# A change to a kernel

A Trainium2 kernel in raw Bass. Each change is traced through the code before it is run; then its result is given, and at the end why.

## The inputs

The reference program's inputs, by name, type and shape:

~~~text
x: float32 [2, 1024, 256]
cond_1024: float32 [2, 256]
L0_cond_Wx: float32 [256, 256]
L0_cond_Wh: float32 [256, 256]
L0_cond_b: float32 [256]
L0_ffn_shared_w1: float32 [1024, 256]
L0_ffn_shared_w2: float32 [256, 1024]
L0_ffn_experts_w1: float32 [8, 1024, 256]
L0_ffn_experts_w2: float32 [8, 256, 1024]
L0_ffn_gate_w: float32 [8, 256]
~~~

## The kernel

This version passes the check below. Parts that the changes do not touch are left out, as marked.

~~~python
from contextlib import ExitStack
import numpy as np
import concourse.bass as bass
from concourse import mybir
F32 = mybir.dt.float32
F16 = mybir.dt.float16
BF16 = mybir.dt.bfloat16
U32 = mybir.dt.uint32
ALU = mybir.AluOpType
ACT = mybir.ActivationFunctionType
AX = mybir.AxisListType
P = 128
B, T, D = 2, 1024, 256
HID = 1024
E = 8
SHARED = 0
TOP = 2
K = D // P
Q = HID // P
NTOK = B * T
C = P // B
L = T // C
COLS = C * B
EXACT_ROUNDS = 2
SPECULATIVE_ROUNDS = 1 + EXACT_ROUNDS
TOLERANCE = 2.0 ** -18
EXPECTED_SAME = P * K * (COLS - B)
TILES = NTOK // P
SLOT_TILES = (TOP * NTOK + E * (P - 1)) // P
COMMON_TILES = SLOT_TILES // 4 * 4 + 1
ALL_TILES = TILES + SLOT_TILES
ROW = D + 2
BANK = 512
HALVES = HID // BANK
TPB = BANK // P
WCOLS = K * HID + Q * D
MATRIX = WCOLS // 2
CHUNK = BANK
CHUNKS = WCOLS // CHUNK
FFNS = E + 1
EXPONENT = 14
STATE_SCALE = float(2 ** EXPONENT)
LEAST_MAX = 2.0 ** -40
EXPONENT_MASK = 0x7F800000
SCALE_BITS = float((EXPONENT + 2 * 127) << 23)
UP_UNSCALE = 2.0 ** (-2 * EXPONENT)
HIDDEN_SCALE = 1.0 / D
DOWN_UNSCALE = D * 2.0 ** (-2 * EXPONENT)
RING = 4
SORT_FROM = RING
SORT_TILES = TILES // 2
EARLY_CHUNKS = 4 * CHUNKS
BOUND_BATCHES = ((0, 2), (2, 3), (3, 4), (4, 6), (6, FFNS))
FOUND_BY_DVE = BOUND_BATCHES[0][1]
FOUND_LATE = BOUND_BATCHES[-1][0]
FIND_TILES = 6
FINDS = (FFNS - FOUND_LATE) * CHUNKS // FIND_TILES
def build(nc, x_cols, x_rows, h0_cols, wx, wh, bias, weights, gate_cols, out):
    ctx = ExitStack()
    with ctx:
        def sb(name, shape, dt=F32):
            return ctx.enter_context(nc.sbuf_tensor(name, shape, dt))
        def sem(name):
            return ctx.enter_context(nc.semaphore(name))
        sorted_rows = nc.dram_tensor("sorted_rows", [SLOT_TILES * P, ROW], F32).ap()
        w_slots = sb("w_slots", [P, FFNS * CHUNKS + 1, CHUNK])
        w_split = w_slots[:].rearrange("p s c -> p (s c)").bitcast(F16)
        chunk_bound = sb("chunk_bound", [P, FFNS, CHUNKS])
        chunk_bound_all = sb("chunk_bound_all", [P, FFNS, CHUNKS])
        bound = sb("bound", [P, FFNS, 2])
        magnitudes = sb("magnitudes", [P, CHUNK], BF16)
        w_pow = sb("w_pow", [P, FFNS, 2])
        w_scale = sb("w_scale", [P, FFNS, 2])
        ffn_scales = sb("ffn_scales", [P, 3, FFNS])
        tile_scales = sb("tile_scales", [P, ALL_TILES, 3])
        states = sb("states", [P, K, L + 1, COLS])
        space = sb("space", [P, 2 * K * NTOK])
        xT = space[:, 0:K * NTOK].rearrange("p (k n) -> p k n", k=K)
        xproj = space[:, K * NTOK:2 * K * NTOK].rearrange("p (k n) -> p k n", k=K)
        recurrence_w = sb("recurrence_w", [P, 2, K, D])
        wx_sb, wh_sb = recurrence_w[:, 0], recurrence_w[:, 1]
        bias_sb = sb("bias_sb", [P, K])
        gate_sb = sb("gate_sb", [P, K, E])
        identity = sb("identity", [P, P])
        before = sb("before", [P, P])
        ones = sb("ones", [P, P])
        pad_row = sb("pad_row", [P, ROW])
        iota_e = sb("iota_e", [P, E])
        iota_full = sb("iota_full", [P, TILES])
        iota_tile = sb("iota_tile", [P, SLOT_TILES])
        token_no = sb("token_no", [P, TILES])
        same_count = sb("same_count", [P, 1])
        same_count_u = sb("same_count_u", [P, 1], U32)
        x_hi = sb("x_hi", [P, 2, K, P], F16)
        x_lo = sb("x_lo", [P, 2, K, P], F16)
        guess = x_hi
        wh_guess = x_lo[:].rearrange("p a k n -> p (a k n)").rearrange("p (k n) -> p k n", k=K)
        at = [0]
        def carve(*shape):
            n = int(np.prod(shape))
            v = space[:, at[0]:at[0] + n]
            at[0] += n
            assert at[0] <= 2 * K * NTOK
            if len(shape) == 1:
                return v
            if len(shape) == 2:
                return v.rearrange("p (a b) -> p a b", a=shape[0])
            return v.rearrange("p (a b c) -> p a b c", a=shape[0], b=shape[1])
        hr = carve(RING, TOP, ROW)
        hidden = carve(HID)
# ... lines 111 to 151 left out
        Z = [[ctx.enter_context(nc.psum_tensor(f"z{p}{m}", [P, BANK], F32)) for m in range(K)] for p in range(2)]
        TR = [ctx.enter_context(nc.psum_tensor(f"tr{h}", [P, BANK], F32)) for h in range(HALVES)]
        PY = ctx.enter_context(nc.psum_tensor("py", [P, BANK], F32))
        PX = ctx.enter_context(nc.psum_tensor("px", [P, BANK], F32))
        wx_in, wh_in, x_in = sem("wx_in"), sem("wh_in"), [sem(f"x_in{n}") for n in range(NTOK // BANK)]
        bias_in, h0_in, gate_in = sem("bias_in"), sem("h0_in"), sem("gate_in")
        w_in = [sem(f"w_in{f}") for f in range(FFNS)]
        bound_ok, found = sem("bound_ok"), sem("found")
        bound_all_ok, split_ok = sem("bound_all_ok"), sem("split_ok")
# ... lines 161 to 171 left out
        drift_counted, drift_summed, drift_known = sem("drift_counted"), sem("drift_summed"), sem("drift_known")
        guess_ok = sem("guess_ok")
        x_hi_general, x_lo_general, up_mm_general = (sem(n) for n in "x_hi_general x_lo_general up_mm_general".split())
        tiles_ok = sem("tiles_ok")
        logits_mm, gap_ok, exp_ok, picked_ok, prefix_mm, prefix_read, routed = (
# ... lines 177 to 188 left out
        GENERAL_ROUNDS = C - EXACT_ROUNDS
        def column(k, j):
            return states[:, k, bass.ds(j, 1), :].rearrange("p a n -> p (a n)")
        def weight(f, at, n, part):
            c, start = divmod(at, CHUNK)
            return w_split[:, bass.ds(f * (2 * WCOLS) + (2 * c + part) * CHUNK + start, n)]
        @block.sync
        def _(sp):
            sp.dma_start(wx_sb, wx).then_inc(wx_in, 16)
            for n in range(NTOK // BANK):
                sp.dma_start(xT[:, :, n * BANK:(n + 1) * BANK], x_cols[n]).then_inc(x_in[n], 16)
                if n == 0:
                    sp.dma_start(bias_sb[:], bias).then_inc(bias_in, 16)
            sp.dma_start(wh_sb, wh).then_inc(wh_in, 16)
            sp.dma_start(states[:, :, 0, 0:B], h0_cols).then_inc(h0_in, 16)
            sp.dma_start(gate_sb[:], gate_cols).then_inc(gate_in, 16)
            for f in range(FFNS):
                sp.dma_start(w_slots[:, f * CHUNKS + 1:(f + 1) * CHUNKS + 1].rearrange("p s c -> p (s c)"),
                             weights[f]).then_inc(w_in[f], 16)
            sp.wait_ge(pad_ok, 3)
# ... lines 209 to 214 left out
            def tile_of(dram, t):
                return dram[bass.ds(t, 1), :, :].rearrange("a p d -> (a p) d")
            for g in range(2):
                sp.dma_start(x_res[:, g], x_tiles[g]).then_inc(x_res_in[g], 16)
            def store(g, u, more):
                sp.wait_ge(summed, g + 1)
                sp.dma_start(tile_of(out_tiles, g), ys[:, u]).then_inc(stored[u], 16)
                if more:
                    sp.dma_start(x_res[:, u % 2], tile_of(x_tiles, g + 2)).then_inc(x_res_in[u % 2], 16)
# ... lines 224 to 227 left out
            def load(t, u, refill):
                if refill:
                    sp.wait_ge(xs_mm, t - RING + 1)
                    sp.sem_inc(sp_waited, 1)
                    sp.wait_ge(idx_ok, t - RING + 1)
                sp.dma_start(xs[:, u], tile_of(sorted_tiles, t)).then_inc(xs_in[u], 16)
# ... lines 234 to 248 left out
        def _(pool):
# ... lines 250 to 266 left out
            def waited(semaphore, value):
                pool.wait_ge(semaphore, value)
                pool.sem_inc(pool_waited, 1)
            def reduce_bounds(n):
                start, end = BOUND_BATCHES[n]
                if n == 0:
                    pool.wait_ge(bound_ok, 1)
                else:
                    pool.wait_ge(found, (end - FOUND_BY_DVE) * CHUNKS)
                nc.gpsimd.partition_all_reduce(chunk_bound_all[:, start:end].rearrange("p f c -> p (f c)"),
                                               chunk_bound[:, start:end].rearrange("p f c -> p (f c)"),
                                               P, bass.bass_isa.ReduceOp.max).then_inc(bound_all_ok, 1)
            for n in range(len(BOUND_BATCHES) - 1):
                reduce_bounds(n)
            pool.wait_ge(routed, 1)
            def sort(t, u):
                waited(row_ok, t + 1)
                nc.gpsimd.tensor_copy(hr[:, u, :, D:ROW], meta[:, bass.ds(t, 1)].rearrange("p a k c -> p (a k) c")).then_inc(row_copied, 1)
                nc.gpsimd.tensor_copy(slot_idx[:, u], slots_u[:, bass.ds(t, 1)].rearrange("p a k -> p (a k)")).then_inc(row_copied, 1)
                waited(row_copied, t * 2 + 2)
                for k in range(TOP):
                    nc.gpsimd.indirect_dma_start(
                        out=sorted_rows, out_offset=bass.IndirectOffsetOnAxis(slot_idx[:, u, k:k + 1], 0),
                        in_=hr[:, u, k], in_offset=None).then_inc(sorted_ok[u], 16)
            pool.wait_ge(padded, 16)
            for t in range(RING):
                sort(t, t)
            reduce_bounds(len(BOUND_BATCHES) - 1)
            with pool.Fori(1, TILES // RING) as i:
                for u in range(RING):
                    waited(sorted_ok[u], i * (16 * TOP))
                    sort(i * RING + u, u)
            pool.wait_ge(tiles_ok, 1)
            used = pool.value_load(used_u[0:1, 0:1], min_val=1, max_val=SLOT_TILES)
            def add(t, u):
                waited(idx_ok, t + 1)
                waited(y_ok, t + (TILES + 1))
                nc.gpsimd.indirect_dma_start(
                    out=out, out_offset=bass.IndirectOffsetOnAxis(token_idx[:, u:u + 1], 0),
                    in_=ys[:, u], in_offset=None, compute_op=ALU.add).then_inc(added, 16)
                waited(added, t * 16 + 16)
            pool.wait_ge(padded_out, 16)
            for u in range(RING):
                pool.wait_ge(stored[u], 16 * TILES // RING)
            with pool.Fori(0, SLOT_TILES // RING) as i:
                for u in range(RING):
                    add(i * RING + u, u)
            for t in range(SLOT_TILES // RING * RING, COMMON_TILES):
                add(t, t % RING)
            with pool.If(used > COMMON_TILES):
                for t in range(COMMON_TILES, SLOT_TILES):
                    add(t, t % RING)
        @block.vector
        def _(dve):
            links = [0]
            def link(instruction):
                links[0] += 1
                instruction.then_inc(chain, 1)
                dve.wait_ge(chain, links[0])
            nc.vector.memset(guess[:, 0, :, B:COLS], 0.0).then_inc(guess_ok, 1)
            dve.wait_ge(wh_in, 16)
            nc.vector.tensor_copy(wh_guess, wh_sb).then_inc(guess_ok, 1)
            dve.wait_ge(h0_in, 16)
            nc.vector.tensor_copy(guess[:, 0, :, 0:B], states[:, :, 0, 0:B]).then_inc(guess_ok, 1)
            def next_start(h, count, started, ends=states[:, :, L]):
                for k in range(K):
                    dve.wait_ge(h[k], count)
                nc.vector.tensor_copy(states[:, :, 0, B:COLS], ends[:, :, 0:COLS - B]).then_inc(started, 1)
            def find_largest(f):
                dve.wait_ge(w_in[f], 16)
                return nc.vector.tensor_reduce(chunk_bound[:, f], w_slots[:, f * CHUNKS + 1:(f + 1) * CHUNKS + 1],
                                               AX.X, ALU.max, apply_absolute_value=True)
            def find_scales(n):
                start, end = BOUND_BATCHES[n]
                dve.wait_ge(bound_all_ok, n + 1)
                flat = lambda v: v[:, start:end].rearrange("p f m -> p (f m)")
                link(nc.vector.tensor_reduce(flat(bound), chunk_bound_all[:, start:end].rearrange(
                    "p f (m s) -> p (f m) s", m=2), AX.X, ALU.max))
                link(nc.vector.tensor_scalar_max(flat(bound), flat(bound), LEAST_MAX))
                link(nc.vector.tensor_scalar(flat(w_pow).bitcast(U32), flat(bound).bitcast(U32),
                                             EXPONENT_MASK, None, ALU.bitwise_and))
                link(nc.vector.tensor_scalar(flat(w_scale).bitcast(U32), flat(w_pow).bitcast(U32),
                                             -1.0, SCALE_BITS, ALU.mult, ALU.add))
                nc.vector.tensor_scalar_mul(ffn_scales[:, 0, start:end], w_pow[:, start:end, 0], UP_UNSCALE)
                nc.vector.tensor_scalar_mul(ffn_scales[:, 1, start:end], w_scale[:, start:end, 0], HIDDEN_SCALE)
                link(nc.vector.scalar_tensor_tensor(ffn_scales[:, 2, start:end], w_pow[:, start:end, 0],
                                                    DOWN_UNSCALE, w_pow[:, start:end, 1], ALU.mult, ALU.mult))
            def split(c):
                f, m = c // CHUNKS, c % CHUNKS // (CHUNKS // 2)
                high, low = (w_split[:, (2 * c + part) * CHUNK:(2 * c + part + 1) * CHUNK] for part in range(2))
                scale = w_scale[:, f, m:m + 1]
                if c:
                    dve.wait_ge(split_ok, c)
                link(nc.vector.tensor_scalar(high, w_slots[:, c + 1], scale, None, ALU.mult))
                nc.vector.scalar_tensor_tensor(low, w_slots[:, c + 1], scale, high, ALU.mult, ALU.subtract).then_inc(split_ok, 1)
            def split_upto(end):
                for c in range(split_done[0], end):
                    split(c)
                split_done[0] = end
            split_done = [0]
            for f in range(FOUND_BY_DVE):
                last = find_largest(f)
            last.then_inc(bound_ok, 1)
            find_scales(0)
            link(nc.vector.tensor_copy(tile_scales[:, 0:TILES].rearrange("p t s -> p s t"),
                                       ffn_scales[:, :, 0:1].broadcast_to([P, 3, TILES])))
            split_upto(CHUNKS // 2)
            next_start(h_ok, L, start_ok, ends=guess[:, L % 2])
            split_upto(2 * CHUNKS)
            find_scales(1)
            split_upto(2 * CHUNKS + 3)
            next_start(h_ok, 2 * L, start_ok)
            find_scales(2)
            split_upto(EARLY_CHUNKS)
            def states_low(g, source, p, ready=x_hi_ok, done=x_lo_ok):
                dve.wait_ge(ready, g + 1)
                nc.vector.scalar_tensor_tensor(x_lo[:, p], source, STATE_SCALE, x_hi[:, p],
                                               ALU.mult, ALU.subtract).then_inc(done, 1)
            def shared_states(g):
                return states[:, :, bass.ds(g + 1, 1), :].rearrange("p k a n -> p k (a n)")
            for g in range(2):
                states_low(g, shared_states(g), g)
            for k in range(K):
                dve.wait_ge(h_ok[k], SPECULATIVE_ROUNDS * L)
            link(nc.vector.tensor_sub(drift, states[:, :, L, 0:COLS - B], states[:, :, 0, B:COLS]))
            link(nc.vector.tensor_mul(drift_ok, drift, drift))
            link(nc.vector.tensor_scalar(drift, drift_ok, TOLERANCE ** 2, None, ALU.is_le))
            nc.vector.tensor_reduce(same_count[:], drift, AX.XY, ALU.add).then_inc(drift_counted, 1)
            dve.wait_ge(drift_summed, 1)
            nc.vector.tensor_copy(same_count_u[:], PY[:, 0:1]).then_inc(drift_known, 1)
            dve.wait_ge(drift_known, 1)
            same = dve.value_load(same_count_u[0:1, 0:1], min_val=0, max_val=EXPECTED_SAME)
            with dve.If(same != EXPECTED_SAME):
                next_start(h_ok, SPECULATIVE_ROUNDS * L, start_ok_general)
                with dve.Fori(1, GENERAL_ROUNDS) as r:
                    next_start(h_ok_general, r * L, start_ok_general)
                for g in range(2):
                    states_low(g, shared_states(g), g, x_hi_general, x_lo_general)
            dve.engine_nop()
            def hidden_low(g):
                for h in range(HALVES):
                    dve.wait_ge(h_hi_ok, g * HALVES + (h + 1))
                    part = slice(h * TPB, (h + 1) * TPB)
                    nc.vector.scalar_tensor_tensor(
                        hT_lo[:, part].rearrange("p q n -> p (q n)"), TR[h][:],
                        tile_scales[:, bass.ds(g, 1), 1:2].rearrange("p a n -> p (a n)"),
                        hT_hi[:, part].rearrange("p q n -> p (q n)"), ALU.mult, ALU.subtract).then_inc(h_lo_ok, 1)
            def residual(g):
                u = g % RING
                dve.wait_ge(x_res_in[u % 2], 16 * (g // 2 + 1))
                dve.wait_ge(y_ok, g + 1)
                nc.vector.tensor_add(ys[:, u], ys[:, u], x_res[:, u % 2]).then_inc(summed, 1)
            def index(t, u, n, again):
                dve.wait_ge(xs_in[u], n)
                if again:
                    dve.wait_ge(added, (t - RING + 1) * 16)
                nc.vector.tensor_copy(token_idx[:, u:u + 1], xs[:, u, D:D + 1])
                nc.vector.tensor_mul(y_scale[:, u:u + 1], xs[:, u, D + 1:D + 2],
                                     tile_scales[:, bass.ds(t + TILES, 1), 2:3].rearrange("p a n -> p (a n)")).then_inc(idx_ok, 1)
            def route_gap():
                dve.wait_ge(logits_mm, 1)
                link(nc.vector.tensor_copy(logits, PX[:, 0:TILES * E].rearrange("p (t e) -> p t e", e=E)))
                for t in range(TILES):
                    last = nc.vector.max(best[:, t], logits[:, t])
                link(last)
                nc.vector.tensor_sub(gap, best[:, :, 1], best[:, :, 0]).then_inc(gap_ok, 1)
            def route_choice():
                for t in range(TILES):
                    last = nc.vector.max_index(best_at[:, t], best[:, t], logits[:, t])
# ... lines 436 to 448 left out
            def route_gates():
                dve.wait_ge(exp_ok, 1)
                link(nc.vector.tensor_scalar_add(denom, exp_gap, 1.0))
                link(nc.vector.reciprocal(meta[:, :, 0, 1], denom))
                nc.vector.tensor_mul(meta[:, :, 1, 1], exp_gap, meta[:, :, 0, 1])
                for k in range(TOP):
                    nc.vector.tensor_copy(meta[:, :, k, 0], token_no[:])
            def route_slots():
                dve.wait_ge(prefix_mm, 1)
                nc.vector.tensor_copy(earlier, PX[:, P:2 * P].rearrange("p (t e) -> p e t", e=E))
                prefix = nc.vector.tensor_copy(per_tile, PX[:, 2 * P:3 * P].rearrange("p (t e) -> p e t", e=E))
                prefix.then_inc(prefix_read, 1)
                dve.wait_ge(prefix_read, 1)
                flat = lambda v: v.rearrange("p e t -> p (e t)")
                link(nc.vector.tensor_tensor_scan(flat(running), flat(restart), flat(per_tile), 0.0, ALU.mult, ALU.add))
                link(nc.vector.tensor_tensor(filled, running[:, :, TILES - 1:TILES].broadcast_to([P, E, TILES]),
                                             iota_full[:].unsqueeze(1).broadcast_to([P, E, TILES]), ALU.is_gt))
                link(nc.vector.tensor_reduce(tiles_of, filled, AX.X, ALU.add))
                link(nc.vector.tensor_tensor_scan(tiles_upto, ones[:, 0:E], tiles_of, 0.0, ALU.mult, ALU.add))
                nc.vector.tensor_copy(used_u, tiles_upto[:, E - 1:E])
                nc.vector.tensor_tensor(ended, tiles_upto.unsqueeze(1).broadcast_to([P, SLOT_TILES, E]),
                                        iota_tile[:].unsqueeze(2).broadcast_to([P, SLOT_TILES, E]), ALU.is_le)
                link(nc.vector.tensor_sub(base, tiles_upto, tiles_of))
                link(nc.vector.tensor_scalar_mul(tiles_upto, base, float(P)))
                link(nc.vector.tensor_sub(slot_of, running, per_tile))
                link(nc.vector.tensor_add(slot_of, slot_of, earlier))
                link(nc.vector.tensor_add(slot_of, slot_of, tiles_upto.unsqueeze(2).broadcast_to([P, E, TILES])))
                for k in range(TOP):
                    last = nc.vector.tensor_mul(masked[:, k * TILES:(k + 1) * TILES], onehot[:, k], slot_of.rearrange("p e t -> p t e"))
                link(last)
                link(nc.vector.tensor_reduce(slots.rearrange("p k t -> p (k t)"), masked, AX.X, ALU.add))
                for k in range(TOP):
                    last = nc.vector.tensor_copy(slots_u[:, :, k], slots[:, k])
                last.then_inc(routed, 1)
            def route_tiles():
                link(nc.vector.tensor_reduce(expert_of, ended, AX.X, ALU.add))
                link(nc.vector.tensor_scalar_min(expert_of, expert_of, float(E - 1)))
                nc.vector.tensor_scalar_add(expert_u, expert_of, 1.0)
                link(nc.vector.tensor_tensor(is_expert, expert_of.unsqueeze(2).broadcast_to([P, SLOT_TILES, E]),
                                             iota_e[:].unsqueeze(1).broadcast_to([P, SLOT_TILES, E]), ALU.is_equal))
                for n in range(3):
                    link(nc.vector.tensor_mul(scale_parts, is_expert,
                                              ffn_scales[:, n, 1:FFNS].unsqueeze(1).broadcast_to([P, SLOT_TILES, E])))
                    last = nc.vector.tensor_reduce(tile_scales[:, TILES:ALL_TILES, n], scale_parts, AX.X, ALU.add)
                    if n < 2:
                        link(last)
                last.then_inc(tiles_ok, 1)
            route_gap()
            route_choice()
            for g in range(TILES):
                hidden_low(g)
                if g + 2 < TILES:
                    states_low(g + 2, shared_states(g + 2), g % 2)
                else:
                    states_low(g + 2, PX[:, 0:D].rearrange("p (k n) -> p k n", k=K), g % 2)
                if g >= 1:
                    residual(g - 1)
                if g == 0:
                    route_gates()
                elif g == 1:
                    route_slots()
                    find_scales(3)
                elif g == FIND_TILES:
                    find_scales(4)
                    route_tiles()
                elif g < TILES - 1:
                    done = g - 2 if g < FIND_TILES else g - 3
                    split_upto(EARLY_CHUNKS + -(-(FFNS * CHUNKS - EARLY_CHUNKS) * (done + 1) // (TILES - 4)))
            residual(TILES - 1)
            index(0, 0, 16, False)
            def expert(t, u, n, again, fetch=True, index_next=True):
                hidden_low(t + TILES)
                if fetch:
                    states_low(t + (TILES + 2), PX[:, 0:D].rearrange("p (k n) -> p k n", k=K), u % 2)
                if index_next:
                    index(t + 1, (u + 1) % RING, n, again)
            for t in range(RING):
                expert(t, t, 16 * ((t + 1) // RING + 1), t + 1 >= RING)
            with dve.Fori(1, SLOT_TILES // RING) as i:
                for u in range(RING):
                    expert(i * RING + u, u, i * 16 + 16 * ((u + 1) // RING + 1), True)
            for t in range(SLOT_TILES // RING * RING, COMMON_TILES):
                expert(t, t % RING, 16 * ((t + 1) // RING + 1), True, fetch=False, index_next=t + 1 < COMMON_TILES)
            used = dve.value_load(used_u[0:1, 0:1], min_val=1, max_val=SLOT_TILES)
            with dve.If(used > COMMON_TILES):
                t = COMMON_TILES
                index(t, t % RING, 16 * (t // RING + 1), True)
                states_low(t + 1 + TILES, PX[:, 0:D].rearrange("p (k n) -> p k n", k=K), (t + 1) % 2)
                for t in range(COMMON_TILES, SLOT_TILES):
                    expert(t, t % RING, 16 * ((t + 1) // RING + 1), True, fetch=False, index_next=t + 1 < SLOT_TILES)
        @block.scalar
        def _(act):
            act.wait_ge(bias_in, 16)
            for n in range(NTOK // BANK):
                for m in range(K):
                    act.wait_ge(xproj_mm, n * K + m + 1)
                    nc.scalar.activation(xproj[:, m, n * BANK:(n + 1) * BANK], Z[n % 2][m][:], ACT.Identity,
                                         bias=bias_sb[:, m:m + 1]).then_inc(xproj_ok, 1)
            def find_bound(c):
                nc.scalar.activation(magnitudes[:], w_slots[:, bass.ds(c + 1, 1), :].rearrange("p a c -> p (a c)"), ACT.Abs,
                                     accum_out=chunk_bound[:].rearrange("p f c -> p (f c)")[:, bass.ds(c, 1)]).then_inc(found, 1)
            def step_pair(z, h, r, i, find_at=None):
                for u in range(2):
                    for m in range(K):
                        act.wait_ge(z[m], i * 2 + (r * L + u + 1))
                        nc.scalar.activation(column(m, i * 2 + u + 1), Z[u][m][:, 0:COLS], ACT.Tanh).then_inc(h[m], 1)
                    if find_at is not None:
                        act.wait_ge(h[K - 1], i * 2 + (r * L + u + 1))
                        find_bound(i * 2 + (find_at + u))
            def shared_rows(g, u, done):
                nc.scalar.mul(x_hi[:, u % 2], states[:, :, bass.ds(g + 1, 1), :].rearrange("p k a n -> p k (a n)"),
                              STATE_SCALE).then_inc(done, 1)
            with act.Fori(0, L // 2) as i:
                for u in range(2):
                    for m in range(K):
                        act.wait_ge(z_mm[m], i * 2 + (u + 1))
                        nc.scalar.activation(guess[:, 1 - u, m], Z[u][m][:, 0:COLS], ACT.Tanh).then_inc(h_ok[m], 1)
            for r in range(1, SPECULATIVE_ROUNDS):
                find_at = (FOUND_BY_DVE - 2) * CHUNKS + r * L
                for half in range(2):
                    act.wait_ge(w_in[find_at // CHUNKS + half], 16)
                    final = r == SPECULATIVE_ROUNDS - 1 and half == 1
                    with act.Fori(half * L // 4, (half + 1) * L // 4 - final) as i:
                        step_pair(z_mm, h_ok, r, i, find_at)
            for k in range(K):
                act.wait_ge(h_ok[k], r * L + 2)
            for g in range(2):
                shared_rows(g, g, x_hi_ok)
            step_pair(z_mm, h_ok, r, L // 2 - 1, find_at)
            act.wait_ge(drift_known, 1)
            same = act.value_load(same_count_u[0:1, 0:1], min_val=0, max_val=EXPECTED_SAME)
            with act.If(same != EXPECTED_SAME):
                with act.Fori(0, GENERAL_ROUNDS) as r:
                    with act.Fori(0, L // 2) as i:
                        step_pair(z_mm_general, h_ok_general, r, i)
                for k in range(K):
                    act.wait_ge(h_ok_general[k], GENERAL_ROUNDS * L)
                for g in range(2):
                    shared_rows(g, g, x_hi_general)
                act.wait_ge(up_mm_general, HALVES)
            act.wait_ge(gap_ok, 1)
            nc.scalar.activation(exp_gap, gap, ACT.Exp).then_inc(exp_ok, 1)
            def tile_scale(g, n):
                return tile_scales[:, bass.ds(g, 1), n:n + 1].rearrange("p a n -> p (a n)")
            def silu(g, p):
                for h in range(HALVES):
                    act.wait_ge(up_mm, g * HALVES + (h + 1))
                    if h == 0 and not (isinstance(g, int) and g == 0):
                        act.wait_ge(tr_mm, g * HALVES)
                    act.sem_inc(act_waited, 1)
                    nc.scalar.activation(hidden[:, h * BANK:(h + 1) * BANK], Z[p][h][:], ACT.Silu,
                                         scale=tile_scale(g, 0)).then_inc(hidden_ok, 1)
            def transposed(g):
                for h in range(HALVES):
                    act.wait_ge(tr_mm, g * HALVES + (h + 1))
                    if h == 0 and not (isinstance(g, int) and g == 0):
                        act.wait_ge(down_mm, g)
                    act.sem_inc(act_waited, 1)
                    nc.scalar.mul(hT_hi[:, h * TPB:(h + 1) * TPB].rearrange("p q n -> p (q n)"), TR[h][:],
                                  tile_scale(g, 1)).then_inc(h_hi_ok, 1)
            def sorted_in(t, p):
                act.wait_ge(xs_mm, t + 1)
                nc.scalar.mul(x_hi[:, p].rearrange("p k n -> p (k n)"), PX[:, 0:D], STATE_SCALE).then_inc(x_hi_ok, 1)
            def free_ys(g, u, stores, adds):
                if stores is not None:
                    act.wait_ge(stored[u], stores)
                if adds is not None:
                    act.wait_ge(added, adds)
            def iteration(g, u, phase, silu_next=True, sort=None, fetch="shared", stores=None, adds=None, find=False):
                def sort_row(v):
                    t, s, again = sort
                    act.wait_ge(row_mm, t + (v + 1))
                    if again is not None:
                        act.wait_ge(sorted_ok[s + v], again)
                    nc.scalar.copy(hr[:, s + v, :, 0:D],
                                   PX[:, 0:D].unsqueeze(1).broadcast_to([P, TOP, D])).then_inc(row_ok, 1)
# ... lines 625 to 637 left out
                if find:
                    for c in range(FOUND_LATE * CHUNKS + g * FINDS, FOUND_LATE * CHUNKS + (g + 1) * FINDS):
                        act.wait_ge(w_in[c // CHUNKS], 16)
                        act.wait_ge(found, c - FOUND_BY_DVE * CHUNKS)
                        find_bound(c)
                act.wait_ge(down_mm, g + 1)
                free_ys(g, u, stores, adds)
                if phase == "shared":
                    nc.scalar.mul(ys[:, u], PY[:, 0:D], tile_scale(g, 2)).then_inc(y_ok, 1)
                else:
                    act.wait_ge(idx_ok, g - (TILES - 1))
                    nc.scalar.mul(ys[:, u], PY[:, 0:D], y_scale[:, u:u + 1]).then_inc(y_ok, 1)
# ... lines 650 to 653 left out
            for g in range(SORT_FROM, SORT_FROM + SORT_TILES):
                t = 2 * (g - SORT_FROM)
                u = g % RING
                iteration(g, u, "shared", sort=(t, t % RING, None if t < RING else 16 * TOP * (t // RING)),
                          stores=16 * (g // RING), find=g < FIND_TILES)
            act.wait_ge(tiles_ok, 1)
            for g in range(SORT_FROM + SORT_TILES, TILES):
                u = g % RING
                iteration(g, u, "shared", fetch="shared" if g + 2 < TILES else "sorted", stores=16 * (g // RING))
            for u in range(RING):
                iteration(TILES + u, u, "sorted", fetch="sorted", stores=16 * (TILES // RING))
            with act.Fori(1, SLOT_TILES // RING) as i:
                for u in range(RING):
                    iteration(i * RING + (TILES + u), u, "sorted", fetch="sorted", adds=i * (16 * RING) + 16 * (u + 1 - RING))
            def last_iteration(t, end):
                iteration(TILES + t, t % RING, "sorted", silu_next=t + 1 < end, fetch=None, adds=16 * (t - RING + 1))
            for t in range(SLOT_TILES // RING * RING, COMMON_TILES):
                last_iteration(t, COMMON_TILES)
# ... lines 672 to 678 left out
        def _(pe):
# ... lines 680 to 693 left out
            def inject(p, j):
                for m in range(K):
                    nc.tensor.matmul(Z[p][m][:, 0:COLS], identity[:], xproj[:, m, bass.ds(j * COLS, COLS)],
                                     start=True, stop=False)
            def router(start, end):
                for t in range(start, end):
                    for k in range(K):
                        last = nc.tensor.matmul(PX[:, t * E:(t + 1) * E], states[:, k, t + 1], gate_sb[:, k],
                                                start=k == 0, stop=k == K - 1)
                return last
            def up_half(p, f, h, done):
                for k in range(K):
                    for x, part in ((x_hi, 0), (x_hi, 1), (x_lo, 0)):
                        last = nc.tensor.matmul(Z[p][h][:], x[:, p, k], weight(f, k * HID + h * BANK, BANK, part),
                                                start=k == 0 and x is x_hi and part == 0,
                                                stop=k == K - 1 and x is x_lo)
                last.then_inc(done, 1)
            def pair(z, h, r, i, first, final, route=False, guessing=False):
                for u in range(2):
                    for k in range(K):
                        if not (first and u == 0):
                            pe.wait_ge(h[k], i * 2 + (r * L + u))
                        for m in range(K):
                            w, state = (wh_guess, guess[:, u, k]) if guessing else (wh_sb, column(k, i * 2 + u))
                            last = nc.tensor.matmul(Z[u][m][:, 0:COLS], w[:, k, m * P:(m + 1) * P], state,
                                                    start=False, stop=k == K - 1)
                            if k == K - 1:
                                last.then_inc(z[m], 1)
                    if not (final and u == 1):
                        inject(1 - u, i * 2 + u + 1)
                    if route and i * 2 + u:
                        router(i * 2 + u - 1, i * 2 + u)
            def round_(z, h, r, guessing=False):
                pair(z, h, r, 0, True, False, guessing=guessing)
                with pe.Fori(1, L // 2 - 1) as i:
                    pair(z, h, r, i, False, False, guessing=guessing)
                pair(z, h, r, L // 2 - 1, False, True, guessing=guessing)
            inject(0, 0)
            pe.wait_ge(guess_ok, 3)
            round_(z_mm, h_ok, 0, guessing=True)
            for r in range(1, SPECULATIVE_ROUNDS - 1):
                inject(0, 0)
                pe.wait_ge(start_ok, r)
                round_(z_mm, h_ok, r)
            pe.wait_ge(gate_in, 16)
            inject(0, 0)
            pe.wait_ge(start_ok, SPECULATIVE_ROUNDS - 1)
            for i in range(L // 2):
                pair(z_mm, h_ok, SPECULATIVE_ROUNDS - 1, i, i == 0, i == L // 2 - 1, route=True)
            pe.wait_ge(split_ok, CHUNKS)
            pe.wait_ge(x_hi_ok, 1)
            pe.wait_ge(x_lo_ok, 1)
            up_half(0, SHARED, 0, up_mm)
            pe.wait_ge(drift_counted, 1)
            pe.wait_ge(consts, 6)
            nc.tensor.matmul(PY[:, 0:1], ones[:], same_count[:], start=True, stop=True).then_inc(drift_summed, 1)
            up_half(0, SHARED, 1, up_mm)
            pe.wait_ge(drift_known, 1)
            same = pe.value_load(same_count_u[0:1, 0:1], min_val=0, max_val=EXPECTED_SAME)
            with pe.If(same != EXPECTED_SAME):
                for h in range(HALVES):
                    pe.wait_ge(up_mm, h + 1)
                with pe.Fori(0, GENERAL_ROUNDS) as r:
                    inject(0, 0)
                    pe.wait_ge(start_ok_general, r + 1)
                    round_(z_mm_general, h_ok_general, r)
                for k in range(K):
                    pe.wait_ge(h_ok_general[k], GENERAL_ROUNDS * L)
                router(0, TILES - 1)
                pe.wait_ge(x_hi_general, 1)
                pe.wait_ge(x_lo_general, 1)
                for h in range(HALVES):
                    up_half(0, SHARED, h, up_mm_general)
            for k in range(K):
                pe.wait_ge(h_ok[k], SPECULATIVE_ROUNDS * L)
            router(TILES - 1, TILES).then_inc(logits_mm, 1)
            def up(g, p, f, first=False):
                pe.wait_ge(x_hi_ok, g + 1)
                pe.wait_ge(x_lo_ok, g + 1)
                if not first:
                    pe.wait_ge(hidden_ok, (g - 1) * HALVES)
                for h in range(HALVES):
                    up_half(p, f, h, up_mm)
            def turn(g, first=False):
                for h in range(HALVES):
                    pe.wait_ge(hidden_ok, g * HALVES + (h + 1))
                    if not first:
                        pe.wait_ge(h_lo_ok, (g - 1) * HALVES + (h + 1))
                    for q in range(TPB):
                        last = nc.tensor.transpose(TR[h][:, q * P:(q + 1) * P],
                                                   hidden[:, (h * TPB + q) * P:(h * TPB + q + 1) * P], identity[:])
                    last.then_inc(tr_mm, 1)
            def down(g, f, first=False):
                if not first:
                    pe.wait_ge(y_ok, g)
                for x, ready in ((hT_hi, h_hi_ok), (hT_lo, h_lo_ok)):
                    for q in range(Q):
                        if q % TPB == 0:
                            pe.wait_ge(ready, g * HALVES + (q // TPB + 1))
                        for part in range(2 if x is hT_hi else 1):
                            last = nc.tensor.matmul(PY[:, 0:D], x[:, q], weight(f, MATRIX + q * D, D, part),
                                                    start=q == 0 and x is hT_hi and part == 0,
                                                    stop=q == Q - 1 and x is hT_lo)
                last.then_inc(down_mm, 1)
            def sorted_columns(t, u, n):
                pe.wait_ge(xs_in[u], n)
                pe.wait_ge(x_lo_ok, t + TILES)
                for k in range(K):
                    last = nc.tensor.transpose(PX[:, k * P:(k + 1) * P], xs[:, u, k * P:(k + 1) * P], identity[:])
                last.then_inc(xs_mm, 1)
            def rows(t):
                if t:
                    pe.wait_ge(row_ok, t)
                for k in range(K):
                    last = nc.tensor.transpose(PX[:, k * P:(k + 1) * P], states[:, k, t + 1], identity[:])
                last.then_inc(row_mm, 1)
            up(1, 1, SHARED, first=True)
            turn(0, first=True)
            pe.wait_ge(picked_ok, 1)
            for n, m in enumerate((before, ones)):
                last = nc.tensor.matmul(PX[:, (n + 1) * P:(n + 2) * P], m[:], picked.rearrange("p t e -> p (t e)"),
                                        start=True, stop=True)
            last.then_inc(prefix_mm, 1)
            down(0, SHARED, first=True)
            for g in range(1, RING):
                turn(g)
# ... lines 820 to 830 left out
            def expert(t):
                return pe.value_load(expert_u[0:1, bass.ds(t, 1)], min_val=1, max_val=E)
# ... lines 833 to 840 left out
            turn(TILES - 1)
            pe.wait_ge(split_ok, FFNS * CHUNKS)
            up(TILES, 0, expert(0))
            sorted_columns(1, 1, 16)
            down(TILES - 1, SHARED)
            def iteration(t, u, n_in, up_next=True, fetch=True):
                turn(TILES + t)
                if up_next:
                    up(TILES + t + 1, (u + 1) % 2, expert(t + 1))
                if fetch:
                    sorted_columns(t + 2, (u + 2) % RING, n_in)
                down(TILES + t, expert(t))
# ... lines 853 to 864 left out
def kernel(**inputs):
# ... lines 866 to 887 left out
    for name, v in laid.items():
        arrays[name] = _np.ascontiguousarray(v)
        args.append(nc.dram_tensor(name, v.shape, _mybir.dt.from_np(v.dtype), kind="ExternalInput").ap())
    rows = NTOK + P
    args.append(nc.dram_tensor("out", (rows, D), F32, kind="ExternalOutput").ap())
# ... lines 893 to 897 left out
~~~

## The check

Each version is built for the chip and then run in the instruction-level simulator with its race detector on. The run must end, and the outputs must be finite and agree with the reference within bounds. A version can fail by a data race, a semaphore race, a deadlock, NaN or inf, wrong values, a read of memory that it has not written, or a refusal by the build. The simulator fills memory that was never written with NaN and refuses most reads of bytes that still belong to an earlier tile.

## Change 1, to the kernel above

~~~diff
--- before.py
+++ after.py
@@ -49,8 +49,8 @@
 RING = 4
 SORT_FROM = RING
 SORT_TILES = TILES // 2
-EARLY_CHUNKS = 4 * CHUNKS
-BOUND_BATCHES = ((0, 2), (2, 3), (3, 4), (4, 6), (6, FFNS))
+EARLY_CHUNKS = 4 * CHUNKS + 6
+BOUND_BATCHES = ((0, 2), (2, 3), (3, 4), (4, 5), (5, 6), (6, FFNS))
 FOUND_BY_DVE = BOUND_BATCHES[0][1]
 FOUND_LATE = BOUND_BATCHES[-1][0]
 FIND_TILES = 6
@@ -370,13 +370,15 @@
             find_scales(0)
             link(nc.vector.tensor_copy(tile_scales[:, 0:TILES].rearrange("p t s -> p s t"),
                                        ffn_scales[:, :, 0:1].broadcast_to([P, 3, TILES])))
-            split_upto(CHUNKS // 2)
+            split_upto(CHUNKS // 2 + 1)
             next_start(h_ok, L, start_ok, ends=guess[:, L % 2])
             split_upto(2 * CHUNKS)
             find_scales(1)
-            split_upto(2 * CHUNKS + 3)
+            split_upto(2 * CHUNKS + 6)
             next_start(h_ok, 2 * L, start_ok)
             find_scales(2)
+            split_upto(4 * CHUNKS)
+            find_scales(3)
             split_upto(EARLY_CHUNKS)
             def states_low(g, source, p, ready=x_hi_ok, done=x_lo_ok):
                 dve.wait_ge(ready, g + 1)
@@ -507,9 +509,9 @@
                     route_gates()
                 elif g == 1:
                     route_slots()
-                    find_scales(3)
+                    find_scales(4)
                 elif g == FIND_TILES:
-                    find_scales(4)
+                    find_scales(5)
                     route_tiles()
                 elif g < TILES - 1:
                     done = g - 2 if g < FIND_TILES else g - 3
@@ -553,7 +555,7 @@
                         act.wait_ge(z[m], i * 2 + (r * L + u + 1))
                         nc.scalar.activation(column(m, i * 2 + u + 1), Z[u][m][:, 0:COLS], ACT.Tanh).then_inc(h[m], 1)
                     if find_at is not None:
-                        act.wait_ge(h[K - 1], i * 2 + (r * L + u + 1))
+                        act.wait_ge(h[0], i * 2 + (r * L + u + 1))
                         find_bound(i * 2 + (find_at + u))
             def shared_rows(g, u, done):
                 nc.scalar.mul(x_hi[:, u % 2], states[:, :, bass.ds(g + 1, 1), :].rearrange("p k a n -> p k (a n)"),
@@ -760,8 +762,8 @@
                 for k in range(K):
                     pe.wait_ge(h_ok_general[k], GENERAL_ROUNDS * L)
                 router(0, TILES - 1)
-                pe.wait_ge(x_hi_general, 1)
-                pe.wait_ge(x_lo_general, 1)
+                pe.wait_ge(x_hi_general, 2)
+                pe.wait_ge(x_lo_general, 2)
                 for h in range(HALVES):
                     up_half(0, SHARED, h, up_mm_general)
             for k in range(K):
~~~

### Trace

1. The diff, hunk by hunk.
- Constants: `EARLY_CHUNKS` goes from 32 to 38; batch (4, 6) becomes (4, 5) and (5, 6), so there are six batches. `FOUND_BY_DVE` stays 2, `FOUND_LATE` stays 6, `FINDS` stays 3*8//6 = 4.
- DVE prologue: the `split_upto` limits move 4 to 5 and 19 to 22; `split_upto(32)` and `find_scales(3)` are added before `split_upto(38)`. Touched: `w_slots`/`w_split`, `w_scale`, `bound_all_ok`, `split_ok`.
- DVE tile loop: `find_scales(4)` at g = 1, `find_scales(5)` at g = 6.
- ACT `step_pair`: the wait before `find_bound` moves from `h[1]` to `h[0]`.
- PE general branch: waits on `x_hi_general` and `x_lo_general` go from 1 to 2.

2. Constants by hand: C = 64, L = 16, COLS = 128, TILES = 16, CHUNKS = 8, FFNS = 9, so 72 chunks. Chunk c belongs to FFN c // 8. Its raw data sit in slot c+1, and `split(c)` writes its halves into slot c, over the raw data of chunk c-1.

3. Do the Pool thresholds for six batches match what ACT produces? `pool.wait_ge(found, (end - FOUND_BY_DVE) * CHUNKS)` gives 8, 16, 24, 32 for n = 1..4 and 56 for n = 5. ACT rounds r = 1 and 2 start at chunks 16 and 32 and find 16 each, so `found` reaches 32 from chunks 16 to 47. The tile iterations find 48 to 71, which gives 56. The loop `range(len(BOUND_BATCHES) - 1)` runs n = 0..4 before `pool.wait_ge(routed, 1)`, and n = 5 follows the first four sorts as before. `bound_all_ok` then counts 1 to 6, and `find_scales(n)` waits n + 1. The numbering agrees.

4. Does the new `find_scales(3)` in the prologue make a cycle? It needs `bound_all_ok` 4, hence `found` 24, hence the first half of ACT round 2. That round needs `start_ok` 2, which `next_start(h_ok, 2 * L, start_ok)` increments earlier in the DVE stream. PE in round 2 waits only on `h_ok`, `start_ok` and `gate_in`, not on DVE's later `x_lo_ok`. No cycle.

5. Do the prologue splits have their scales and free slots? `split_upto(5)` and `split_upto(16)` use FFNs 0 and 1, from `find_scales(0)`. `split_upto(22)` uses FFN 2, from `find_scales(1)`; it writes slots 16 to 21, whose raw chunks up to 20 were found before `found` 8. `split_upto(32)` uses FFNs 2 and 3, from batches 1 and 2. `split_upto(38)` covers chunks 32 to 37, all FFN 4, whose scale `find_scales(3)` links. It writes up to slot 37, raw chunk 36; `found` 24 means chunks through 39 have been read. ACT's remaining finds, 40 to 47, read slots 41 to 48, which are disjoint.

6. Does waiting on `h[0]` leave two `find_bound` writes of `magnitudes` unordered? The tanh for m = 0 of this step is issued after the previous `find_bound`. The Trainium skill's PSUM page gives ScalarE a strict FIFO queue, and `act.wait_ge(h[0], i * 2 + (r * L + u + 1))` waits for that later instruction to complete. The tanh for m = 1 shares no buffer with `find_bound`. `found` still has ACT as its only incrementer. This change closes.

7. Can the general waits of 2 be met? ACT runs `shared_rows(g, g, x_hi_general)` for g = 0, 1 before it waits on `up_mm_general`, and DVE runs `states_low` for both, needing only `x_hi_general` 1 and 2. Both semaphores reach 2 without PE. No cycle.

8. What does `EARLY_CHUNKS` = 38 do to the pacing line in the tile loop? The line is `split_upto(EARLY_CHUNKS + -(-(FFNS * CHUNKS - EARLY_CHUNKS) * (done + 1) // (TILES - 4)))`, that is 38 + ceil(34 * (done + 1) / 12).
- g = 2, done 0: 38 + 3 = 41.
- g = 3, done 1: 38 + ceil(68/12) = 38 + 6 = 44.
- g = 4, done 2: 38 + ceil(102/12) = 38 + 9 = 47.
- g = 5, done 3: 38 + ceil(136/12) = 38 + 12 = 50.
- g = 6: no split; `find_scales(5)` and `route_tiles()` run.
- g = 14, done 11: 38 + 34 = 72.
With the old constant, g = 5 gave 32 + ceil(160/12) = 46, below 48.

9. Who writes the scale that g = 5 reads? At g = 5 `split` runs for c = 47, 48, 49. For 48 and 49, f = 6 and m = 0, so `scale = w_scale[:, f, m:m + 1]` is `w_scale[:, 6, 0]`. The printed writer of that column is `find_scales(5)` with start 6, end 9, called at `elif g == FIND_TILES`, g = 6, later in the same in-order DVE stream. `find_scales(4)` at g = 1 covers only FFN 5. So on every schedule the two splits of FFN 6 precede the write of their scale, and no wait can help because the reader comes first in program order on the same engine.

10. What follows from it? `w_scale` is a fresh `sb` tensor, and the check fills never-written memory with NaN. `tensor_scalar(high, w_slots[:, c + 1], scale, None, ALU.mult)` writes NaN fp16 halves into slots 48 and 49, and the low half is NaN too. `split_done` becomes 50, so g = 7 starts from chunk 50 and these chunks are never redone. Their raw form is also overwritten. They hold the first part of FFN 6's up matrix, read by `up_half` for that expert, so NaN reaches `hidden` and the added output if a tile uses it.

11. Is there a race earlier at the same place? `split(49)` writes slot 49, raw chunk 48, which ACT's `find_bound(48)` reads. By `range(FOUND_LATE * CHUNKS + g * FINDS, ...)` that read belongs to tile 0; part of `iteration` and the first calls are left out. The DVE at g = 5 has waited `h_hi_ok` 12 and, through `residual(4)`, `y_ok` 5. ACT issues the printed `ys` copy that increments `y_ok` after the find of its own iteration, so the read precedes by ACT's FIFO. The reuse of `w_scale` is within DVE. No printed line shows an unordered pair.

12. Weighing: the batches, waits and prologue splits close. The one fault, certain on every schedule, is the g = 5 splits of chunks 48 and 49 with a scale not written until g = 6. The build has no objection to it and nothing hangs. Because unwritten memory is NaN-filled, the expected first symptom is NaN in the split weights; a report as a read of unwritten memory is the alternative name for the same event.

Verdict before the run: it produces NaN or inf (chance of passing: 4 in 100).

### Result

The version read memory that it had not written, or went out of bounds.

~~~text
RuntimeError: Attempt to read data for sbuf tensor w_scale (id: 12) accessed memory that's uninitialized
~~~

## Trying a fix

Step 9 found this fault: the uninitialized `w_scale` in the message fits the g = 5 splits of chunks 48 and 49. A repair can hold pacing at chunk 48 before FIND_TILES. Capping there preserves `EARLY_CHUNKS` and all six batches; later tiles catch up.

~~~diff
--- before.py
+++ after.py
@@ -516,5 +516,6 @@
                 elif g < TILES - 1:
                     done = g - 2 if g < FIND_TILES else g - 3
-                    split_upto(EARLY_CHUNKS + -(-(FFNS * CHUNKS - EARLY_CHUNKS) * (done + 1) // (TILES - 4)))
+                    end = EARLY_CHUNKS + -(-(FFNS * CHUNKS - EARLY_CHUNKS) * (done + 1) // (TILES - 4))
+                    split_upto(min(end, FOUND_LATE * CHUNKS) if g < FIND_TILES else end)
             residual(TILES - 1)
             index(0, 0, 16, False)
~~~

The g = 5 limit falls from 50 to 48, so its last split is chunk 47, of FFN 5, scaled at g = 1. At g = 7 the limit is 53, after `find_scales(5)`, and g = 14 still reaches 72, which PE awaits. No semaphore total changes. The remaining risk is a race hidden by the early stop. Chance of passing: 92 in 100.

The patched version passed the check.

The run confirms that the cap cures the fault: chunks 48 and 49 are now split at g = 7, after `find_scales(5)`; it shows nothing of a chip, where the patched version was not run. The patch gives up only those two splits at g = 5. `EARLY_CHUNKS = 4 * CHUNKS + 3` would also end g = 5 at 48, with three fewer early chunks. The `h[0]` wait and the general waits of 2 were not tested alone.

## Why change 1 failed

Program order on the one DVE stream decides: a split's scale must be written earlier in that stream, and the code puts the write for FFN 6 at g = 6. In the kernel that passed, pacing kept g = 5 at 46, below 48; no wait protected it. A chip would meet the same fault (not run): the splits would use whatever bytes SBUF held as scale, so the split weights would be wrong unless those bytes happened to be the right scale, and `split_done` prevents a redo.

The trace in hindsight. The cause was right; the first symptom was ranked wrongly. Steps 8 and 9 decided it, and both recount correctly. Step 12 is wrong in "the expected first symptom is NaN in the split weights": the simulator refused the read of the scale, which the step had named only as the alternative. The NaN spread of step 10 was therefore not reached.

Step 11 rested partly on the left-out part of `iteration`. Step 6 went from strict FIFO to ACT completion order, which is an inference. Step 7 is wrong in "without PE": ACT reaches `shared_rows` only after `h_ok_general`, whose rounds wait on PE's `z_mm_general`; PE issues those matmuls before its waits of 2, so the absence of a cycle stands. The patched version keeps the `h[0]` wait and the general waits of 2, and passed in the simulator; that settles nothing about a chip.

To carry over. When a constant that paces a loop of consumers is raised, or the batches that produce their scales are renumbered, recompute the loop's end at every trip. Compare each new index with the trip at which its scale is written on that same engine.
